# A change to a kernel

A Trainium2 kernel in raw Bass. Each change is traced through the code before it is run; then its result is given, and at the end why.

## The inputs

The reference program's inputs, by name, type and shape:

~~~text
L0_attn_hidden_states: float32 [2, 512, 256]
L0_attn_Wq: float32 [256, 2048]
L0_attn_Wk: float32 [256, 2048]
L0_attn_Wv: float32 [256, 2048]
L0_attn_Wo: float32 [2048, 256]
L0_attn_bo: float32 [256]
L0_ffn_router_w: float32 [256, 8]
L0_ffn_gate_w: float32 [8, 256, 256]
L0_ffn_up_w: float32 [8, 256, 256]
L0_ffn_down_w: float32 [8, 256, 256]
L0_ffn_shared_gate_w: float32 [256, 256]
L0_ffn_shared_up_w: float32 [256, 256]
L0_ffn_shared_down_w: float32 [256, 256]
L1_attn_Wqkv: float32 [256, 384]
L1_attn_bqkv: float32 [384]
L1_attn_Wo: float32 [256, 256]
L1_attn_bo: float32 [256]
L1_ffn_router_w: float32 [256, 8]
L1_ffn_gate_w: float32 [8, 256, 256]
L1_ffn_up_w: float32 [8, 256, 256]
L1_ffn_down_w: float32 [8, 256, 256]
L1_ffn_shared_gate_w: float32 [256, 256]
L1_ffn_shared_up_w: float32 [256, 256]
L1_ffn_shared_down_w: float32 [256, 256]
~~~

## The kernel

This version passes the check below. Parts that the changes do not touch are left out, as marked.

~~~python
from contextlib import ExitStack
import concourse.bass as bass
from concourse import mybir
F32 = mybir.dt.float32
F32R = mybir.dt.float32r
BF16 = mybir.dt.bfloat16
I32 = mybir.dt.int32
U32 = mybir.dt.uint32
ALU = mybir.AluOpType
ACT = mybir.ActivationFunctionType
AX = mybir.AxisListType
P = 128
B, S, D = 2, 512, 256
NT = B * S // P
TB = S // P
KC = D // P
EPS = 1e-5
INNER = 2048
SL = 512
NS = INNER // SL
CH = SL // P
HC = 64
E, F = 8, 256
FC = F // P
NR = NT + E - 1
NSF = 4
NU = NT + NR
def routed(u):
    return u - NSF if NSF <= u < NSF + NR else None
def shared_tile(u):
    return u if u < NSF else u - NR
NQ, NKV, HD = 32, 8, 8
GH = NQ // NKV
QKV = HD * (NQ + 2 * NKV)
KEND = HD * (NQ + NKV)
HW = 64
MAXAT = 6 * HD
VW = 32
NG = B * NKV
SCALE = float(1.0 / HD ** 0.5)
def build(nc, a, out, phases=4):
    ctx = ExitStack()
    with ctx:
        def sem(name):
            return ctx.enter_context(nc.semaphore(name))
        arena_at = [0]
        names = {}
        def at(name, shape, dt, where):
            n = 1
            for d in shape[1:]:
                n *= d
            size = n * (2 if dt == BF16 else 4)
            t = nc.alloc_sbuf_tensor_at(name, shape, dt, offset=where[0])
            where[0] += (size + 31) // 32 * 32
            assert where[0] <= LIMIT, (name, where[0], LIMIT, here[0])
            return t
        base = nc.sbuf_base
        LIMIT = nc.sbuf_usable_end
        fence = ctx.enter_context(nc.sbuf_tensor("arena", [P, (LIMIT - base - 256) // 4], F32))
        here = [(base + 31) // 32 * 32]
        x = at("x", [P, NT, D], F32, here)
        in_xn = [here[0]]
        xn = at("xn", [P, NT, D], F32, here)
        in_xT = [here[0]]
        xT = at("xT", [P, KC, B * S], F32, here)
        in_y, l1_in_y = [here[0]], [here[0]]
        y = at("y", [P, NT, D], F32, here)
        ident = at("ident", [P, P], F32, here)
        identb = at("identb", [P, P], BF16, here)
        ones = at("ones", [P, P], F32, here)
        onesb = at("onesb", [P, P], BF16, here)
        below = at("below", [P, P], BF16, here)
        same_head = at("same_head", [P, P], F32, here)
        pick_r = at("pick_r", [P, CH, P], F32R, here)
        up_to = at("up_to", [P, E, E], F32, here)
        rows_at = at("rows_at", [P, NT], F32, here)
        tile_no = at("tile_no", [P, 16], F32, here)
        rank_key = at("rank_key", [P, E], F32, here)
        mhalf = at("mhalf", [P, NT], F32, here)
        stat = at("stat", [P, NT, 6], F32, here)
        mv = at("mv", [P, NT, 2], F32, here)
        var = [at(f"var{i}", [P, NT], F32, here) for i in range(2)]
        nmean = [at(f"nmean{i}", [P, NT], F32, here) for i in range(2)]
        rstd = [at(f"rstd{i}", [P, NT], F32, here) for i in range(2)]
        shift = [at(f"shift{i}", [P, NT], F32, here) for i in range(2)]
        bo0 = at("bo0", [P, D], F32, here)
        bo1 = at("bo1", [P, D], F32, here)
        zeros = at("zeros", [P, D], F32, here)
        router = [at(f"router{l}", [P, KC, 32], F32, here) for l in range(2)]
        shared_gu = at("shared_gu", [P, KC, 2 * F], F32, here)
        shared_d = at("shared_d", [P, FC, D], F32, here)
        l0 = [here[0]]
        xT_hi = at("xT_hi", [P, KC, B * S], F32R, in_xT)
        xT_lo = at("xT_lo", [P, KC, B * S], F32R, in_y)
# ... lines 95 to 106 left out
        kv = [at(f"kv{b}", [P, CH, P], F32, l0) for b in range(B)]
        pick = at("pick", [P, CH, P], F32, in_kv)
        kvo_hi = [at(f"kvo_hi{b}", [P, CH, D], F32R, l0) for b in range(B)]
        kvo_lo = [at(f"kvo_lo{b}", [P, CH, D], F32R, l0) for b in range(B)]
        ksum = at("ksum", [P, SL], F32, in_xn)
        ksum_t = at("ksum_t", [P, 2, SL], F32, l0)
        nk = [at(f"nk{b}", [P, CH * 34], F32, l0) for b in range(B)]
        rec = at("rec", [P, P], F32, in_xn)
        rec_hi = [at(f"rec_hi{b}", [P, SL], F32R, w) for b, w in enumerate((in_xn, l0))]
        rec_lo = [at(f"rec_lo{b}", [P, SL], F32R, w) for b, w in enumerate((in_xn, l0))]
        me = [here[0]]
        w_gu = at("w_gu", [P, E, KC, 2 * F], F32, me)
        in_wd = me[0]
        w_d = at("w_d", [P, E, FC, D], F32, me)
        y_shared = at("y_shared", [P, NT, D], F32, me)
        xg = [at(f"xg{i}", [P, D], F32, me) for i in range(4)]
        xgT = [at(f"xgT{i}", [P, KC, P], F32, me) for i in range(2)]
        sg = [at(f"sg{i}", [P, F], F32, me) for i in range(2)]
        h = [at(f"h{i}", [P, F], F32, me) for i in range(2)]
        hT = [at(f"hT{i}", [P, FC, P], F32, me) for i in range(2)]
        yr = [at(f"yr{i}", [P, D], F32, me) for i in range(4)]
        lgT = at("lgT", [P, 2 * P], F32, me)
# ... lines 129 to 141 left out
        slot = at("slot", [P, NT], U32, me)
# ... lines 143 to 160 left out
        bqkv = at("bqkv", [P, QKV], F32, l1)
        wqkv = at("wqkv", [P, KC, QKV], F32, l1)
        wo1 = at("wo1", [P, KC, D], F32, l1)
# ... lines 164 to 167 left out
        rest, ks = [rest0, rest1], [ks0, ks1]
        qT1 = [at(f"qT1_{i}", [P, 2, S], BF16, l1_in_y) for i in range(2)]
        qT2 = [at(f"qT2_{i}", [P, 2, S], BF16, l1_in_y) for i in range(2)]
        att = xn
        psum = ctx.enter_context(nc.psum_tensor("psum", [P, 8 * 512], F32))
        ps = [psum[:, i * 512:(i + 1) * 512] for i in range(8)]
        sorted_x = [nc.dram_tensor(f"sorted_x{l}", [NR * P, D], F32).ap() for l in range(2)]
        sorted_y = [nc.dram_tensor(f"sorted_y{l}", [NR * P, D], F32).ap() for l in range(2)]
        x_loaded = sem("x_loaded")
        small_loaded = sem("small_loaded")
        consts = sem("consts")
        const_casts = sem("const_casts")
        zeroed = sem("zeroed")
        var_ready, rstd_ready = ([sem(f"{n}_{of}") for of in "xy"] for n in ("var_ready", "rstd_ready"))
        dve_chain = sem("dve_chain")
        xn_ready, xT_made, xT_ready = sem("xn_ready"), sem("xT_made"), sem("xT_ready")
        x_summed = sem("x_summed")
        last_summed = sem("last_summed")
        stored = sem("stored")
        w_loaded = {n: sem(f"w_loaded_{n}") for n in ("k", "q", "v", "o")}
        w_hi_ready, w_lo_ready = ({n: sem(f"w_{p}_{n}") for n in "kq"} for p in ("hi", "lo"))
        split_hi, split_lo, xT_lo_ready = sem("split_hi"), sem("split_lo"), sem("xT_lo_ready")
        product = sem("product")
# ... lines 191 to 199 left out
        def trio(name):
            return [sem(f"{name}{l}") for l in range(2)]
        moe_w, shared_w = trio("moe_w"), trio("shared_w")
        lgT_ready, logits_made, hot_ready, rank_made = trio("lgT_ready"), trio("logits_made"), trio("hot_ready"), trio("rank_made")
        rank_read, logits_read = trio("rank_read"), trio("logits_read")
        slot_ready, expert_ready = trio("slot_ready"), trio("expert_ready")
        best_ready, score_ready, scaled = trio("best_ready"), trio("score_ready"), trio("scaled")
        scattered = trio("scattered")
        xg_loaded = [[sem(f"xg_loaded{l}_{i}") for i in range(4)] for l in range(2)]
        xgT_made, xgT_ready = trio("xgT_made"), trio("xgT_ready")
        gu_made, silu_ready, h_ready = trio("gu_made"), trio("silu_ready"), trio("h_ready")
        hT_made, hT_ready, d_made, yr_ready = trio("hT_made"), trio("hT_ready"), trio("d_made"), trio("yr_ready")
        yr_stored = [[sem(f"yr_stored{l}_{i}") for i in range(4)] for l in range(2)]
        gathered = [[sem(f"gathered{l}_{t}") for t in range(NT)] for l in range(2)]
        qkv_made, qkv_ready, turn_copied = (sem(n) for n in ("qkv_made", "qkv_ready", "turn_copied"))
        q_stacked, k_stacked = trio("q_stacked"), trio("k_stacked")
        ks0_consts, l1_consts, l1_loaded, part_ready = sem("ks0_consts"), sem("l1_consts"), sem("l1_loaded"), sem("part_ready")
        turned = sem("turned")
        s1_made, max_read, max_ready = sem("s1_made"), sem("max_read"), sem("max_ready")
        s2_made, exp_ready = sem("s2_made"), sem("exp_ready")
# ... lines 220 to 223 left out
        def split_mm(o, lhs, rhs, start, stop, **kw):
            nc.tensor.matmul(o, lhs[0], rhs[0], start=start, stop=False, **kw)
            nc.tensor.matmul(o, lhs[0], rhs[1], start=False, stop=False, **kw)
            return nc.tensor.matmul(o, lhs[1], rhs[0], start=False, stop=stop, **kw)
        HEAD = [("Q", 0, j) for j in range(2, CH)] + [("G", 0, c) for c in range(KC)] + [("S", 0, 0)]
        HEAD += [("KV", 0, 0)] + [("G", 1, c) for c in range(KC)] + [("N", 0, 0)]
        HEAD += [("Q", 1, 0), ("Q", 1, 1), ("S", 1, 0), ("Q", 1, 2), ("Q", 1, 3), ("KV", 1, 0), ("N", 1, 0)]
        TAIL = [("BC", 0, 0), ("KVO", 0, 0), ("K+", 0, 0), ("BC", 0, 1), ("KVO", 0, 1), ("K+", 0, 1), ("BC", 0, 2),
# ... lines 232 to 235 left out
        STREAM = [(0, ("K", b, t)) for b in range(B) for t in range(TB)] + [(0, ("Q", 0, j)) for j in range(2)]
# ... lines 237 to 240 left out
        PRODUCTS = [x_ for x_ in STREAM if x_[1][0] != "OUT"]
        BY_ACT = [x_ for x_ in PRODUCTS if x_[1][0] in ("K", "G", "Q", "KVO")]
        BY_DVE = [x_ for x_ in PRODUCTS if x_[1][0] in ("K", "S", "KV", "N", "KVO", "BC")]
        BANKS = 4
        def made(s, n):
            return PRODUCTS.index((s, n)) + 1
        def act_through(s, n):
            return BY_ACT.index((s, n)) + 1
        def dve_through(s, n):
            return BY_DVE.index((s, n)) + 1
        def bank(s, n):
            return ps[PRODUCTS.index((s, n)) % BANKS]
        acc = [[ps[4 + 2 * b + i] for i in range(2)] for b in range(B)]
        NORMS = 8
        def load(eng, dst, src, s):
            return eng.dma_start(dst, src).then_inc(s, 16)
        def sync_program(sp):
# ... lines 258 to 275 left out
                if s:
                    sp.wait_ge(product, made(s - 1, ("KVO", 1, 1)))
                load(sp, stage["o"][:], rows[:, s * CH:(s + 1) * CH, :], w_loaded["o"])
                if s == 1:
                    small_loads(sp)
            for p in range(1, phases):
                if p == 2:
                    load(sp, wqkv[:], a["L1_attn_Wqkv"].rearrange("(c p) n -> p c n", p=P), l1_loaded)
                    load(sp, bqkv[:], a["L1_attn_bqkv"].partition_broadcast(P), l1_loaded)
                    load(sp, wo1[:], a["L1_attn_Wo"].rearrange("(c p) n -> p c n", p=P), l1_loaded)
                else:
                    sp_moe(sp, p // 2)
            for t in range(NT):
                sp.wait_ge(x_summed, (phases - 1) * NT + t + 1)
                sp.dma_start(out.rearrange("b (t p) d -> p (b t) d", p=P)[:, t, :], x[:, t, :]).then_inc(stored, 16)
            sp.wait_ge(stored, 16 * NT)
        def small_loads(sp):
            for dst, name in ((bo0, "L0_attn_bo"), (bo1, "L1_attn_bo")):
                load(sp, dst[:], a[name].partition_broadcast(P), small_loaded)
            sp.wait_ge(consts, N_CONSTS)
            for l in range(2):
                load(sp, router[l][:, :, 0:E], a[f"L{l}_ffn_router_w"].rearrange("(c p) n -> p c n", p=P), small_loaded)
            for l in range(2):
                for i in range(NR):
                    load(sp, sorted_x[l][i * P:(i + 1) * P, :], zeros[:], zeroed)
        SMALL = 16 * 4
        def shared_loads(sp, l):
            pre = f"L{l}_ffn_"
            if l:
                sp.wait_ge(gu_made[0], NU)
                sp.wait_ge(d_made[0], NU)
            for i, n in enumerate(("gate", "up")):
                load(sp, shared_gu[:, :, i * F:(i + 1) * F], a[f"{pre}shared_{n}_w"].rearrange("(c p) f -> p c f", p=P),
                     shared_w[l])
            load(sp, shared_d[:], a[f"{pre}shared_down_w"].rearrange("(c p) f -> p c f", p=P), shared_w[l])
        def sp_moe(sp, l):
            pre = f"L{l}_ffn_"
            shared_loads(sp, l)
            sp.wait_ge(y_ready, (2 * l + 1) * NT)
            for e in range(E):
                for i, n in enumerate(("gate", "up")):
                    load(sp, w_gu[:, e, :, i * F:(i + 1) * F], a[f"{pre}{n}_w"][e].rearrange("(c p) f -> p c f", p=P),
                         moe_w[l])
                load(sp, w_d[:, e], a[f"{pre}down_w"][e].rearrange("(c p) f -> p c f", p=P), moe_w[l])
            sp.wait_ge(scattered[l], 16 * NT)
            def fetch(r):
                if r >= 4:
                    sp.wait_ge(xgT_made[l], r - 3)
                load(sp, xg[r % 4][:], sorted_x[l][r * P:(r + 1) * P, :], xg_loaded[l][r % 4])
            for r in range(NR + 5):
                if r < NR:
                    fetch(r)
                if r >= 5:
                    o = r - 5
                    sp.wait_ge(yr_ready[l], NSF + o + 1)
                    load(sp, sorted_y[l][o * P:(o + 1) * P, :], yr[o % 4][:], yr_stored[l][o % 4])
        N_CONSTS = 13
        def gpsimd_program(pool):
            g = nc.gpsimd
            count = [0]
            def link(ins):
                count[0] += 1
                ins.then_inc(pool_chain, 1)
                pool.wait_ge(pool_chain, count[0])
            def weight_lo(n, s):
                full, hi, lo = {"k": (wk_f, wk_hi, wk_lo), "q": (wq_f, wq_hi, wq_lo)}[n]
                if s:
                    pool.wait_ge(product, made(s - 1, (n.upper(), 1, TB - 1)))
                pool.wait_ge(w_hi_ready[n], s + 1)
                g.tensor_tensor(lo[:], full[:], hi[:].bitcast(F32), ALU.subtract).then_inc(w_lo_ready[n], 1)
            g.memset(zeros[:], 0.0).then_inc(consts, 1)
            g.memset(ones[:], 1.0).then_inc(consts, 1)
            g.memset(mhalf[:], -0.5).then_inc(consts, 1)
            link(g.memset(ident[:], 0.0))
            g.affine_select(out=ident[:], in_=ident[:], compare_op=ALU.not_equal, fill=1.0, base=0,
                            pattern=[[-1, P]], channel_multiplier=1).then_inc(consts, 1)
            for half in range(2):
                pool_rstd(pool, 0, 0, half)
            weight_lo("k", 0)
            weight_lo("q", 0)
            link(g.memset(below[:], 1.0))
            g.affine_select(out=below[:], in_=below[:], compare_op=ALU.is_gt, fill=0.0, base=0,
                            pattern=[[1, P]], channel_multiplier=-1).then_inc(consts, 1)
            link(g.memset(pick[:], 0.0))
            for t in range(TB):
                ins = g.affine_select(out=pick[:], in_=pick[:], compare_op=ALU.not_equal, fill=1.0, base=-32 * t,
                                      pattern=[[-2, CH], [-1, 2], [0, P // 2]], channel_multiplier=1)
                if t < TB - 1:
                    link(ins)
            ins.then_inc(consts, 1)
            link(g.memset(up_to[:], 1.0))
            g.affine_select(out=up_to[:], in_=up_to[:], compare_op=ALU.is_ge, fill=0.0, base=0,
                            pattern=[[1, E], [-1, E]], channel_multiplier=0).then_inc(consts, 1)
            kw = dict(channel_multiplier=0, allow_small_or_imprecise_dtypes=True)
            g.iota(rows_at[:], pattern=[[P, NT]], base=0, **kw).then_inc(consts, 1)
            g.iota(tile_no[:], pattern=[[1, 16]], base=0, **kw).then_inc(consts, 1)
            g.iota(rank_key[:], pattern=[[-1, E]], base=E, **kw).then_inc(consts, 1)
            g.memset(onesb[:], 1.0).then_inc(consts, 1)
            for l in range(2):
                g.memset(router[l][:], 0.0).then_inc(consts, 1)
            pool_l0(pool, link, weight_lo)
            for p in range(1, phases):
                norms = [(1, p - 1, 0), (1, p - 1, 1), (0, p, 0), (0, p, 1)]
                for of, block_, half in norms if p != 3 else [norms[i] for i in (0, 2, 1, 3)]:
                    pool_rstd(pool, of, block_, half)
                if p == 2:
                    pool_l1_loop(pool, link)
                if p != 2:
                    pool_moe(pool, p // 2)
            for half in range(2):
                pool_rstd(pool, 1, phases - 1, half)
        def pool_rstd(pool, of, p, half):
            sl = slice(half * TB, (half + 1) * TB)
            n = 2 * p + half
            pool.wait_ge(consts, 3)
            pool.wait_ge(var_ready[of], 2 * (n + 1))
            nc.gpsimd.tensor_tensor(rstd[of][:, sl], var[of][:, sl], mhalf[:, sl], ALU.pow).then_inc(rstd_ready[of], 1)
            pool.wait_ge(rstd_ready[of], 2 * n + 1)
            nc.gpsimd.tensor_tensor(shift[of][:, sl], nmean[of][:, sl], rstd[of][:, sl],
                                    ALU.mult).then_inc(rstd_ready[of], 1)
        def pool_l1(pool):
            g = nc.gpsimd
            g.memset(vals[:], 0.0).then_inc(l1_consts, 1)
            g.memset(ks[1][:].bitcast(F32), 0.0).then_inc(l1_consts, 1)
            for b in range(B):
                g.memset(qs[b][:, :, :, MAXAT:HW].bitcast(F32), 0.0).then_inc(l1_consts, 1)
            pool.wait_ge(l1_consts, 4)
            for ver in range(2):
                at_ = ver * HW + MAXAT
                g.memset(ks[1][:, :, :, ver, at_:at_ + 3], 1.0).then_inc(l1_consts, 1)
            g.memset(vals[:, :, :, HD:HD + 1], 1.0).then_inc(l1_consts, 1)
        def pool_l0(pool, link, weight_lo):
            g = nc.gpsimd
            for half in range(2):
                sl = slice(half * TB, (half + 1) * TB)
                pool.wait_ge(split_hi, half + 1)
                g.tensor_tensor(xn_lo[:, sl], xn[:, sl], xn_hi[:, sl].bitcast(F32), ALU.subtract).then_inc(split_lo, 1)
            pool.wait_ge(split_lo, 2)
            for b in range(B):
                for zero in (nk[b], rec_hi[b], rec_lo[b]):
                    g.memset(zero[:].bitcast(F32), 0.0).then_inc(rec_zeroed, 1)
            for s in range(NS):
                for b in range(B):
                    pool.wait_ge(dve_done, dve_through(s, ("K", b, TB - 1)))
                    hi, lo = k_hi[b][:].bitcast(F32), k_lo[b][:].bitcast(F32)
                    if s or b:
                        pool.wait_ge(product, made(s, ("S", 0, 0)) if b else made(s - 1, ("S", 1, 0)))
                    link(g.tensor_tensor(ksum_t[:], hi[:, 0:2], hi[:, 2:4], ALU.add))
                    link(g.tensor_tensor(rest_of(lo)[0], lo[:, 0], lo[:, 1], ALU.add))
# ... lines 425 to 429 left out
                    weight_lo("k", s + 1)
                    weight_lo("q", s + 1)
        def rest_of(_):
            return [ksum[:]]
        def pool_moe(pool, l):
            g = nc.gpsimd
            pool.wait_ge(zeroed, 16 * 2 * NR)
            pool.wait_ge(slot_ready[l], 1)
            for t in range(NT):
                pool.wait_ge(scaled[l], t + 1)
                g.indirect_dma_start(sorted_x[l][:, :], bass.IndirectOffsetOnAxis(ap=slot[:, t:t + 1], axis=0),
                                     xn[:, t, :], None).then_inc(scattered[l], 16)
            if l == 0 and phases > 2:
                pool_l1(pool)
            for i in range(4):
                n = len([r for r in range(NR) if r % 4 == i])
                pool.wait_ge(yr_stored[l][i], 16 * n)
            for t in range(NT):
                g.indirect_dma_start(y[:, t, :], None, sorted_y[l][:, :],
                                     bass.IndirectOffsetOnAxis(ap=slot[:, t:t + 1], axis=0)).then_inc(gathered[l][t], 16)
        def vector_program(dve):
            v = nc.vector
            count = [0]
            def link(ins):
                count[0] += 1
                ins.then_inc(dve_chain, 1)
                dve.wait_ge(dve_chain, count[0])
            def mark(ins):
                count[0] += 1
                ins.then_inc(dve_chain, 1)
            def settle():
                dve.wait_ge(dve_chain, count[0])
            dve.wait_ge(consts, 4)
            v.tensor_copy(identb[:], ident[:]).then_inc(const_casts, 1)
            for i in range(2):
                for j in range(2):
                    v.memset(same_head[i * HC:(i + 1) * HC, j * HC:(j + 1) * HC], float(i == j)).then_inc(const_casts, 1)
            def stats(src, half, make=None, y_before=0):
                of = int(src is y)
                tiles = range(half * TB, (half + 1) * TB)
# ... lines 470 to 479 left out
                sl = slice(half * TB, (half + 1) * TB)
                v.tensor_scalar(var[of][:, sl], mv[:, sl, 1], EPS, None, ALU.add).then_inc(var_ready[of], 1)
                v.tensor_scalar(nmean[of][:, sl], mv[:, sl, 0], -1.0, None, ALU.mult).then_inc(var_ready[of], 1)
            def close_y(p, half, make_y):
                stats(y, half, make_y, p * NT)
# ... lines 485 to 498 left out
            def residual(p, make_y):
                if p == 2:
                    close_y(p, 1, make_y)
                    close_x(p, 1)
                else:
                    for half in range(2):
                        close_y(p, half, make_y)
                    for half in range(2):
                        close_x(p, half)
            def turn_lo(i):
                dve.wait_ge(xT_ready, i + 1)
                cols = slice(i * 256, (i + 1) * 256)
                v.tensor_tensor(xT_lo[:, :, cols], ps[4 + i][:].rearrange("p (c n) -> p c n", c=KC),
                                xT_hi[:, :, cols].bitcast(F32), ALU.subtract).then_inc(xT_lo_ready, 1)
# ... lines 513 to 523 left out
            def l0_y(t):
                dve.wait_ge(out_done, t // TB + 1)
                v.tensor_tensor(y[:, t, :], acc[t // TB][t % TB // 2][:, t % 2 * D:(t % 2 + 1) * D], bo0[:],
                                ALU.add).then_inc(y_ready, 1)
# ... lines 528 to 533 left out
            def q_low(s, b, j):
                dve.wait_ge(q_hi_ready, (s * B + b) * CH + j + 1)
                v.tensor_tensor(q_lo[b][:, j], q[b][:, j], q_hi[b][:, j].bitcast(F32), ALU.subtract).then_inc(q_lo_ready, 1)
# ... lines 537 to 583 left out
        def dve_moe(dve, link, l):
# ... lines 585 to 613 left out
            link(v.tensor_reduce(slot_f[:], place[:], AX.X, ALU.add))
            v.tensor_copy(slot[:], slot_f[:]).then_inc(slot_ready[l], 1)
            dve.wait_ge(score_ready[l], 1)
            for t in range(NT):
                v.tensor_scalar(xn[:, t, :], xn[:, t, :], score[:, t:t + 1], None, ALU.mult).then_inc(scaled[l], 1)
            link(v.tensor_tensor(past[:], tile_no[:].unsqueeze(2).to_broadcast([P, 16, E]),
                                 tiles_end[:].unsqueeze(1).to_broadcast([P, 16, E]), ALU.is_ge))
# ... lines 621 to 623 left out
            for i in range(NU + 2):
# ... lines 625 to 629 left out
                if i >= 2:
# ... lines 631 to 633 left out
                    if r is not None and r >= 4:
                        dve.wait_ge(yr_stored[l][r % 4], 16 * (r // 4))
                    dst = y_shared[:, shared_tile(u), :] if r is None else yr[r % 4][:]
                    v.tensor_copy(dst, ps[6 + u % 2][:, 0:D]).then_inc(yr_ready[l], 1)
            dve.wait_ge(yr_ready[l], NU)
            def moe_y(t):
                dve.wait_ge(gathered[l][t], 16)
                v.tensor_tensor(y[:, t, :], y[:, t, :], y_shared[:, t, :], ALU.add).then_inc(y_ready, 1)
            return moe_y
        def scalar_program(act):
            def turn(p, i):
                act.wait_ge(xT_made, 4 * p + i + 1)
                cols = slice(i * 256, (i + 1) * 256)
                dst = xT_hi if p == 0 else xT
                nc.scalar.activation(dst[:, :, cols], ps[i if p else 4 + i][:].rearrange("p (c n) -> p c n", c=KC),
                                     ACT.Copy).then_inc(xT_ready, 1)
            def weight_hi(n, s):
                full, hi = {"k": (wk_f, wk_hi), "q": (wq_f, wq_hi)}[n]
                if s:
                    act.wait_ge(product, made(s - 1, (n.upper(), 1, TB - 1)))
                    act.wait_ge(w_lo_ready[n], s)
                act.wait_ge(w_loaded[n], 16 * (s + 1))
                nc.scalar.activation(hi[:], full[:], ACT.Copy).then_inc(w_hi_ready[n], 1)
            def normalise(p):
                for half in range(2):
                    if p == 0 and half == 1:
                        weight_hi("k", 0)
                    act.wait_ge(rstd_ready[0], 2 * (2 * p + half + 1))
                    for t in range(half * TB, (half + 1) * TB):
                        nc.scalar.activation(xn[:, t, :], x[:, t, :], ACT.Identity, bias=shift[0][:, t:t + 1],
                                             scale=rstd[0][:, t:t + 1]).then_inc(xn_ready, 1)
                    turn(p, 2 * half)
                    turn(p, 2 * half + 1)
            def complete(p):
                for t in range(NT):
                    if p == phases - 1:
                        act.wait_ge(last_summed, t + 1)
                        act.wait_ge(rstd_ready[1], 2 * (2 * p + t // TB + 1))
                    nc.scalar.activation(x[:, t, :], x[:, t, :], ACT.Identity,
                                         bias=shift[1][:, t:t + 1]).then_inc(x_summed, 1)
            normalise(0)
            weight_hi("q", 0)
            for s, n in PRODUCTS:
                kind, b, i = n
                pt = bank(s, n)
                if (s, n) in BY_ACT:
# ... lines 680 to 686 left out
                    elif kind == "Q":
                        if s:
                            act.wait_ge(q_lo_ready, ((s - 1) * B + b) * CH + i + 1)
                        nc.scalar.activation(q[b][:, i], pt[:], ACT.Relu).then_inc(act_done, 1)
                    else:
# ... lines 692 to 700 left out
            for p in range(1, phases):
# ... lines 702 to 704 left out
                    act_l1(act)
                else:
                    act_moe(act, p // 2)
                if p == 1 and phases > 2:
                    act.wait_ge(gu_made[0], NU)
                    nc.scalar.activation(ks0[:].bitcast(F32).rearrange("p t g v n -> p (t g v n)").rearrange(
                        "p (r d) -> p r d", d=D), zeros[:].unsqueeze(1).to_broadcast([P, TB * NKV * P // D, D]),
                        ACT.Copy).then_inc(ks0_consts, 1)
                    act.wait_ge(ks0_consts, 1)
                    for ver in range(2):
                        at_ = ver * HW + MAXAT
                        nc.scalar.activation(ks0[:, :, :, ver, at_:at_ + 3], ones[:, 0:TB * NKV * 3].rearrange(
                            "p (t g i) -> p t g i", t=TB, g=NKV), ACT.Copy).then_inc(ks0_consts, 1)
            complete(phases - 1)
        def act_moe(act, l):
            act.wait_ge(best_ready[l], 1)
            nc.scalar.activation(score[:], best[:], ACT.Sigmoid).then_inc(score_ready[l], 1)
            for i in range(-2, NU + 1):
# ... lines 723 to 735 left out
                if 0 <= r < NR:
                    act.wait_ge(xgT_made[l], r + 1)
                    if r >= 2:
                        act.wait_ge(gu_made[l], i + 1)
                    nc.scalar.activation(xgT[r % 2][:], ps[r % 2][:, 0:D].rearrange("p (c n) -> p c n", c=KC),
                                         ACT.Copy).then_inc(xgT_ready[l], 1)
        def tensor_program(pe):
            mm = nc.tensor.matmul
            def turn_x(p):
                if p == 0:
                    pe.wait_ge(consts, 4)
                for i in range(4):
                    for t in (2 * i, 2 * i + 1):
                        pe.wait_ge(xn_ready, NT * p + t + 1)
                        for c in range(KC):
                            last = nc.tensor.transpose(ps[i if p else 4 + i][:, c * 256 + t % 2 * P:c * 256 + (t % 2 + 1) * P],
                                                       xn[:, t, c * P:(c + 1) * P], ident[:])
                    last.then_inc(xT_made, 1)
# ... lines 754 to 761 left out
        def pe_l0(pe):
            mm = nc.tensor.matmul
            def out_mm(s, b, t, j):
                o = acc[b][t // 2][:, t % 2 * D:(t % 2 + 1) * D]
                tok = slice(t * P, (t + 1) * P)
                return split_mm(o, (q_hi[b][:, j, tok], q_lo[b][:, j, tok]), (kvo_hi[b][:, j], kvo_lo[b][:, j]),
                                start=(s == 0 and j == 0 and t % 2 == 0), stop=(s == NS - 1 and j == CH - 1),
                                skip_group_check=True)
            for s, n in STREAM:
                kind, b, i = n
                if kind == "OUT":
                    if i % 2 == 0:
                        pe.wait_ge(dve_done, dve_through(s, ("KVO", b, i // 2)))
                    pe.wait_ge(q_lo_ready, (s * B + b) * CH + i + 1)
                    for t in range(TB):
                        last = out_mm(s, b, t, i)
# ... lines 778 to 823 left out
                elif kind == "N":
                    pe.wait_ge(dve_done, dve_through(s, ("S", b, 0)))
                    pe.wait_ge(act_done, act_through(s, ("Q", b, CH - 1)))
                    for j in range(CH):
                        for t in range(TB):
# ... lines 829 to 841 left out
        def pe_moe(pe, l):
# ... lines 843 to 856 left out
            def ranks():
                pe.wait_ge(hot_ready[l], 1)
                for t in range(NT):
                    o = ps[7][:, t * E:(t + 1) * E]
                    for j in range(t):
                        mm(o, onesb[:], hot[:, j], start=(j == 0), stop=False)
                    mm(o, below[:], hot[:, t], start=(t == 0), stop=True)
                for j in range(NT):
                    last = mm(ps[7][:, NT * E:(NT + 1) * E], onesb[:], hot[:, j], start=(j == 0), stop=(j == NT - 1))
                last.then_inc(rank_made[l], 1)
# ... lines 867 to 885 left out
            def turn_h(u):
                pe.wait_ge(h_ready[l], u + 1)
                if u >= 2:
                    pe.wait_ge(hT_ready[l], u - 1)
                for c in range(FC):
                    last = nc.tensor.transpose(ps[4 + u % 2][:, c * P:(c + 1) * P], h[u % 2][:, c * P:(c + 1) * P], ident[:])
                last.then_inc(hT_made[l], 1)
            def turn_rows(r):
                pe.wait_ge(xg_loaded[l][r % 4], 16 * (r // 4 + 1))
                if r >= 2:
                    pe.wait_ge(xgT_ready[l], r - 1)
                for c in range(KC):
                    last = nc.tensor.transpose(ps[r % 2][:, c * P:(c + 1) * P], xg[r % 4][:, c * P:(c + 1) * P], ident[:])
                last.then_inc(xgT_made[l], 1)
            def down(u):
                r = routed(u)
                pe.wait_ge(hT_ready[l], u + 1)
                if u == 0:
                    pe.wait_ge(logits_read[l], 1)
                elif u == 1:
                    pe.wait_ge(rank_read[l], 1)
                else:
                    pe.wait_ge(yr_ready[l], u - 1)
                for c in range(FC):
                    w = shared_d[:, c] if r is None else w_d[:, bass.ds(experts[r], 1), c, :]
                    last = mm(ps[6 + u % 2][:, 0:D], hT[u % 2][:, c], w, start=(c == 0), stop=(c == FC - 1))
                last.then_inc(d_made[l], 1)
# ... lines 913 to 929 left out
        STEPS = NG * TB
        LAG = 7
        PROJ_AT = STEPS + 1
        PROJ_BANK = [ps[2 + t % 2] for t in range(TB)] + ps[TB:NT]
        QKV_BANK = (4, 5, 6, 0, 1, 2, 3, 4)
# ... lines 935 to 948 left out
        END = STEPS + 12
        FIRST = [("k", 0, t) for t in range(TB)] + [("q1", 0, 0)]
        TURNS = FIRST + [x_ for c_ in range(END) for x_ in turns_at(c_)]
        BY_READER = {"act": [x_ for x_ in TURNS if x_[0] != "o"], "dve": [x_ for x_ in TURNS if x_[0] == "o"]}
        def turn_no(what):
            return TURNS.index(what) + 1
        def turn_bank(n):
            return ps[(7, 5, 6, 7, 5)[n] if n < len(FIRST) else 7]
        LAST_IN_BANK = {3: 0, 4: 1, 5: 3}
        def wait_read(eng, what):
            if what[0] == "o":
                eng.wait_ge(att_ready, BY_READER["dve"].index(what) + 1)
            else:
                eng.wait_ge(turn_copied, BY_READER["act"].index(what) + 1)
        def act_l1(act):
            def copy_turn(what):
                kind, b, i = what
                act.wait_ge(turned, turn_no(what))
                turned_ = turn_bank(TURNS.index(what)).bitcast(BF16)
                if kind == "k":
                    half, t = i // TB, i % TB
                    dst, src = kT[b][:, half * 4:half * 4 + 4, :, t * P:(t + 1) * P], turned_.rearrange(
                        "p (g w n) -> p g w n", g=4, w=2)
                else:
                    dst, src = (qT1 if kind == "q1" else qT2)[i % 2][:], turned_.rearrange("p (i n) -> p i n", i=2)
                nc.scalar.activation(dst, src, ACT.Copy).then_inc(turn_copied, 1)
            def query_stack(hh, i):
                act.wait_ge(part_ready, 3 * hh + i + 1)
                for t in range(TB):
                    stack_queries(nc.scalar, 0, t, i, HALVES[hh]).then_inc(q_stacked[0], 1)
# ... lines 979 to 1002 left out
        HALVES = (slice(0, NQ // 2), slice(NQ // 2, NQ))
        QUERY_AT = ((0, 3), (3, 2), (5, 1))
        def stack_queries(eng, b, t, i, heads=slice(0, NQ)):
            at_, n = QUERY_AT[i]
            nh = heads.stop - heads.start
            dst = qs[b][:, t, heads, at_ * HD:(at_ + n) * HD].rearrange("p h (n d) -> p h n d", d=HD)
            src = part[b][i][:, t, heads.start * HD:heads.stop * HD].rearrange(
                "p (h d) -> p h d", d=HD).unsqueeze(2).to_broadcast([P, nh, n, HD])
            if eng is nc.scalar:
                return eng.activation(dst, src, ACT.Copy)
            return eng.tensor_copy(dst, src)
        def stack_keys(eng, b, ver, at_, i):
            return eng.tensor_copy(ks[b][:, :, :, ver, ver * HW + at_ * HD:ver * HW + (at_ + 1) * HD],
                                   part[b][i][:, :, NQ * HD:].rearrange("p t (g d) -> p t g d", d=HD))
        KEY_PARTS = (0, 1, 2, 0, 1, 0)
# ... lines 1018 to 1020 left out
            def split(k, tiles, cols):
                i = k // 2
                src = qkv[:, b * TB + tiles.start:b * TB + tiles.stop, cols] if i == 0 else rest[b][i - 1][:, tiles, cols]
                if k % 2 == 0:
                    link(g.tensor_copy(part[b][i][:, tiles, cols], src))
                else:
                    link(g.tensor_tensor(rest[b][i][:, tiles, cols], src, part[b][i][:, tiles, cols], ALU.subtract))
# ... lines 1028 to 1100 left out
            def scores2(d, i):
                n, kc = d // TB, d % TB
                b, g = n // NKV, n % NKV
                if kc == 0 and i == 0:
                    wait_read(pe, ("q2", 0, n))
                for ver in range(2):
                    k = d * GH + 2 * i + ver
                    if k >= 2:
                        pe.wait_ge(exp_ready, k - 1)
                    mm(ps[4 + ver], kT[b][:, g, ver, kc * P:(kc + 1) * P], qT2[n % 2][:, i, :], start=True,
                       stop=True).then_inc(s2_made, 1)
            def weigh(d):
                n, kc = d // TB, d % TB
                b, g = n // NKV, n % NKV
                pe.wait_ge(exp_ready, (d + 1) * GH)
                if kc == 0 and n:
                    pe.wait_ge(oT_ready, n)
                for j in range(GH):
                    last = mm(ps[6][j * VW:(j + 1) * VW, :], vals[:, b * TB + kc, g, :], pr[d % 3][:, j],
                              start=(kc == 0), stop=(kc == TB - 1), skip_group_check=True)
                last.then_inc(av_done, 1)
# ... lines 1122 to 1134 left out
            def project(t):
                if t < TB:
                    pe.wait_ge(att0_copied, t + 1)
                    if t >= 2:
                        pe.wait_ge(y_ready, 2 * NT + t - 1)
                else:
                    pe.wait_ge(att1_copied, t - TB + 1)
                for c in range(KC):
                    last = mm(PROJ_BANK[t][:, 0:D], xT[:, c, t * P:(t + 1) * P], wo1[:, c],
                              start=(c == 0), stop=(c == KC - 1))
                last.then_inc(proj_made, 1)
# ... lines 1146 to 1175 left out
            def take(t):
                dve.wait_ge(qkv_made, t + 1)
                v.tensor_tensor(qkv[:, t, :], ps[QKV_BANK[t]][:, 0:QKV], bqkv[:], ALU.add).then_inc(qkv_ready, 1)
# ... lines 1179 to 1193 left out
            def query_step(hh, k):
                i, cols = k // 2, slice(HALVES[hh].start * HD, HALVES[hh].stop * HD)
                src = qkv[:, 0:TB, cols] if i == 0 else rest[0][i - 1][:, :, cols]
                if k % 2 == 0:
                    v.tensor_copy(part[0][i][:, :, cols], src).then_inc(part_ready, 1)
                    dve.wait_ge(part_ready, 3 * hh + i + 1)
                else:
                    link(v.tensor_tensor(rest[0][i][:, :, cols], src, part[0][i][:, :, cols], ALU.subtract))
# ... lines 1202 to 1208 left out
            def maximum(c, i):
                n, t = c // TB, c % TB
                dve.wait_ge(s1_made, 2 * c + i + 1)
                if t == 0 and n >= 2:
                    dve.wait_ge(max_ready, n - 1)
                v.tensor_reduce(mx[n % 2][:, t, 2 * i:2 * i + 2], psum[:, i * 1024:(i + 1) * 1024].rearrange(
                    "p (h n) -> p h n", h=2), AX.X, ALU.max, negate=True).then_inc(max_read, 1)
# ... lines 1216 to 1228 left out
            def l1_y(t):
                dve.wait_ge(proj_made, t + 1)
                v.tensor_tensor(y[:, t, :], PROJ_BANK[t][:, 0:D], bo1[:], ALU.add).then_inc(y_ready, 1)
            def copy_att(t):
                dve.wait_ge(attT_made, t + 1)
                v.tensor_copy(xT[:, :, t * P:(t + 1) * P],
                              ps[t % 2][:, 0:D].rearrange("p (c n) -> p c n", c=KC)).then_inc(att0_copied, 1)
# ... lines 1236 to 1257 left out
        def _(eng):
            sync_program(eng)
        @block.gpsimd
        def _(eng):
            gpsimd_program(eng)
        @block.vector
        def _(eng):
            vector_program(eng)
        @block.scalar
        def _(eng):
            scalar_program(eng)
        @block.tensor
        def _(eng):
            tensor_program(eng)
_INS = ['L0_attn_hidden_states', 'L0_attn_Wq', 'L0_attn_Wk', 'L0_attn_Wv', 'L0_attn_Wo', 'L0_attn_bo',
# ... lines 1273 to 1276 left out
def kernel(**inputs):
# ... lines 1278 to 1282 left out
    for name in _INS:
        arr = np.ascontiguousarray(inputs[name])
        arrays[f"in_{name}"] = arr
        args[name] = nc.dram_tensor(f"in_{name}", arr.shape, mybir.dt.from_np(arr.dtype), kind="ExternalInput").ap()
    out = nc.dram_tensor("out_x", (B, S, D), F32, kind="ExternalOutput").ap()
# ... lines 1288 to 1291 left out
~~~

## The check

Each version is built for the chip and then run in the instruction-level simulator with its race detector on. The run must end, and the outputs must be finite and agree with the reference within bounds. A version can fail by a data race, a semaphore race, a deadlock, NaN or inf, wrong values, a read of memory that it has not written, or a refusal by the build. The simulator fills memory that was never written with NaN and refuses most reads of bytes that still belong to an earlier tile.

## Change 1, to the kernel above

~~~diff
--- before.py
+++ after.py
@@ -23,7 +23,8 @@
 E, F = 8, 256
 FC = F // P
 NR = NT + E - 1
-NSF = 4
+NSF = 6
+NXG = 8
 NU = NT + NR
 def routed(u):
     return u - NSF if NSF <= u < NSF + NR else None
@@ -60,7 +61,8 @@
         here = [(base + 31) // 32 * 32]
         x = at("x", [P, NT, D], F32, here)
         in_xn = [here[0]]
-        xn = at("xn", [P, NT, D], F32, here)
+        xn_id = at("xn_id", [P, NT, D + 1], F32, here)
+        xn = xn_id[:, :, 0:D]
         in_xT = [here[0]]
         xT = at("xT", [P, KC, B * S], F32, here)
         in_y, l1_in_y = [here[0]], [here[0]]
@@ -75,6 +77,7 @@
         up_to = at("up_to", [P, E, E], F32, here)
         rows_at = at("rows_at", [P, NT], F32, here)
         tile_no = at("tile_no", [P, 16], F32, here)
+        pad_no = at("pad_no", [P, NR], U32, here)
         rank_key = at("rank_key", [P, E], F32, here)
         mhalf = at("mhalf", [P, NT], F32, here)
         stat = at("stat", [P, NT, 6], F32, here)
@@ -110,7 +113,7 @@
         kvo_lo = [at(f"kvo_lo{b}", [P, CH, D], F32R, l0) for b in range(B)]
         ksum = at("ksum", [P, SL], F32, in_xn)
         ksum_t = at("ksum_t", [P, 2, SL], F32, l0)
-        nk = [at(f"nk{b}", [P, CH * 34], F32, l0) for b in range(B)]
+        nk = [at(f"nk{b}", [P, CH * 34], F32, in_xn) for b in range(B)]
         rec = at("rec", [P, P], F32, in_xn)
         rec_hi = [at(f"rec_hi{b}", [P, SL], F32R, w) for b, w in enumerate((in_xn, l0))]
         rec_lo = [at(f"rec_lo{b}", [P, SL], F32R, w) for b, w in enumerate((in_xn, l0))]
@@ -119,7 +122,7 @@
         in_wd = me[0]
         w_d = at("w_d", [P, E, FC, D], F32, me)
         y_shared = at("y_shared", [P, NT, D], F32, me)
-        xg = [at(f"xg{i}", [P, D], F32, me) for i in range(4)]
+        xg = [at(f"xg{i}", [P, D + 1], F32, me) for i in range(NXG)]
         xgT = [at(f"xgT{i}", [P, KC, P], F32, me) for i in range(2)]
         sg = [at(f"sg{i}", [P, F], F32, me) for i in range(2)]
         h = [at(f"h{i}", [P, F], F32, me) for i in range(2)]
@@ -171,8 +174,8 @@
         att = xn
         psum = ctx.enter_context(nc.psum_tensor("psum", [P, 8 * 512], F32))
         ps = [psum[:, i * 512:(i + 1) * 512] for i in range(8)]
-        sorted_x = [nc.dram_tensor(f"sorted_x{l}", [NR * P, D], F32).ap() for l in range(2)]
-        sorted_y = [nc.dram_tensor(f"sorted_y{l}", [NR * P, D], F32).ap() for l in range(2)]
+        sorted_x = [nc.dram_tensor(f"sorted_x{l}", [NR * P, D + 1], F32).ap() for l in range(2)]
+        routed_y = [nc.dram_tensor(f"routed_y{l}", [NR + B * S, D], F32).ap() for l in range(2)]
         x_loaded = sem("x_loaded")
         small_loaded = sem("small_loaded")
         consts = sem("consts")
@@ -181,6 +184,7 @@
         var_ready, rstd_ready = ([sem(f"{n}_{of}") for of in "xy"] for n in ("var_ready", "rstd_ready"))
         dve_chain = sem("dve_chain")
         xn_ready, xT_made, xT_ready = sem("xn_ready"), sem("xT_made"), sem("xT_ready")
+        numbered = sem("numbered")
         x_summed = sem("x_summed")
         last_summed = sem("last_summed")
         stored = sem("stored")
@@ -205,12 +209,12 @@
         slot_ready, expert_ready = trio("slot_ready"), trio("expert_ready")
         best_ready, score_ready, scaled = trio("best_ready"), trio("score_ready"), trio("scaled")
         scattered = trio("scattered")
-        xg_loaded = [[sem(f"xg_loaded{l}_{i}") for i in range(4)] for l in range(2)]
+        xg_loaded = [[sem(f"xg_loaded{l}_{i}") for i in range(NXG)] for l in range(2)]
         xgT_made, xgT_ready = trio("xgT_made"), trio("xgT_ready")
         gu_made, silu_ready, h_ready = trio("gu_made"), trio("silu_ready"), trio("h_ready")
         hT_made, hT_ready, d_made, yr_ready = trio("hT_made"), trio("hT_ready"), trio("d_made"), trio("yr_ready")
         yr_stored = [[sem(f"yr_stored{l}_{i}") for i in range(4)] for l in range(2)]
-        gathered = [[sem(f"gathered{l}_{t}") for t in range(NT)] for l in range(2)]
+        gathered = [[sem(f"gathered{l}_{t}") for t in range(0, NT, 2)] for l in range(2)]
         qkv_made, qkv_ready, turn_copied = (sem(n) for n in ("qkv_made", "qkv_ready", "turn_copied"))
         q_stacked, k_stacked = trio("q_stacked"), trio("k_stacked")
         ks0_consts, l1_consts, l1_loaded, part_ready = sem("ks0_consts"), sem("l1_consts"), sem("l1_loaded"), sem("part_ready")
@@ -279,11 +283,7 @@
                 if s == 1:
                     small_loads(sp)
             for p in range(1, phases):
-                if p == 2:
-                    load(sp, wqkv[:], a["L1_attn_Wqkv"].rearrange("(c p) n -> p c n", p=P), l1_loaded)
-                    load(sp, bqkv[:], a["L1_attn_bqkv"].partition_broadcast(P), l1_loaded)
-                    load(sp, wo1[:], a["L1_attn_Wo"].rearrange("(c p) n -> p c n", p=P), l1_loaded)
-                else:
+                if p != 2:
                     sp_moe(sp, p // 2)
             for t in range(NT):
                 sp.wait_ge(x_summed, (phases - 1) * NT + t + 1)
@@ -297,7 +297,9 @@
                 load(sp, router[l][:, :, 0:E], a[f"L{l}_ffn_router_w"].rearrange("(c p) n -> p c n", p=P), small_loaded)
             for l in range(2):
                 for i in range(NR):
-                    load(sp, sorted_x[l][i * P:(i + 1) * P, :], zeros[:], zeroed)
+                    load(sp, sorted_x[l][i * P:(i + 1) * P, 0:D], zeros[:], zeroed)
+                sp.dma_start(sorted_x[l].rearrange("(r p) d -> p r d", p=P)[:, :, D:D + 1],
+                             pad_no[:].bitcast(F32).unsqueeze(2), allow_slow_non_contiguous=True).then_inc(zeroed, 16)
         SMALL = 16 * 4
         def shared_loads(sp, l):
             pre = f"L{l}_ffn_"
@@ -319,17 +321,21 @@
                 load(sp, w_d[:, e], a[f"{pre}down_w"][e].rearrange("(c p) f -> p c f", p=P), moe_w[l])
             sp.wait_ge(scattered[l], 16 * NT)
             def fetch(r):
-                if r >= 4:
-                    sp.wait_ge(xgT_made[l], r - 3)
-                load(sp, xg[r % 4][:], sorted_x[l][r * P:(r + 1) * P, :], xg_loaded[l][r % 4])
-            for r in range(NR + 5):
-                if r < NR:
-                    fetch(r)
-                if r >= 5:
-                    o = r - 5
-                    sp.wait_ge(yr_ready[l], NSF + o + 1)
-                    load(sp, sorted_y[l][o * P:(o + 1) * P, :], yr[o % 4][:], yr_stored[l][o % 4])
-        N_CONSTS = 13
+                if r >= NXG:
+                    sp.wait_ge(yr_stored[l][(r - NXG) % 4], 16 * ((r - NXG) // 4 + 1))
+                load(sp, xg[r % NXG][:], sorted_x[l][r * P:(r + 1) * P, :], xg_loaded[l][r % NXG])
+            for r in range(NR):
+                fetch(r)
+            if l == 0 and phases > 2:
+                load(sp, wqkv[:], a["L1_attn_Wqkv"].rearrange("(c p) n -> p c n", p=P), l1_loaded)
+                load(sp, bqkv[:], a["L1_attn_bqkv"].partition_broadcast(P), l1_loaded)
+                load(sp, wo1[:], a["L1_attn_Wo"].rearrange("(c p) n -> p c n", p=P), l1_loaded)
+            for i in range(4):
+                sp.wait_ge(yr_stored[l][i], 16 * len([r for r in range(NR) if r % 4 == i]))
+            rows = routed_y[l][NR:, :].rearrange("(t p) d -> p t d", p=P)
+            for t in range(0, NT, 2):
+                load(sp, y[:, t:t + 2, :], rows[:, t:t + 2, :], gathered[l][t // 2])
+        N_CONSTS = 14
         def gpsimd_program(pool):
             g = nc.gpsimd
             count = [0]
@@ -369,6 +375,7 @@
             kw = dict(channel_multiplier=0, allow_small_or_imprecise_dtypes=True)
             g.iota(rows_at[:], pattern=[[P, NT]], base=0, **kw).then_inc(consts, 1)
             g.iota(tile_no[:], pattern=[[1, 16]], base=0, **kw).then_inc(consts, 1)
+            g.iota(pad_no[:], pattern=[[1, NR]], base=0, channel_multiplier=0).then_inc(consts, 1)
             g.iota(rank_key[:], pattern=[[-1, E]], base=E, **kw).then_inc(consts, 1)
             g.memset(onesb[:], 1.0).then_inc(consts, 1)
             for l in range(2):
@@ -433,20 +440,21 @@
             return [ksum[:]]
         def pool_moe(pool, l):
             g = nc.gpsimd
-            pool.wait_ge(zeroed, 16 * 2 * NR)
+            g.iota(xn_id[:, :, D:D + 1].bitcast(U32), pattern=[[P, NT], [0, 1]], base=NR,
+                   channel_multiplier=1).then_inc(numbered, 1)
+            pool.wait_ge(numbered, l + 1)
+            pool.wait_ge(zeroed, 16 * 2 * (NR + 1))
             pool.wait_ge(slot_ready[l], 1)
             for t in range(NT):
                 pool.wait_ge(scaled[l], t + 1)
                 g.indirect_dma_start(sorted_x[l][:, :], bass.IndirectOffsetOnAxis(ap=slot[:, t:t + 1], axis=0),
-                                     xn[:, t, :], None).then_inc(scattered[l], 16)
+                                     xn_id[:, t, :], None).then_inc(scattered[l], 16)
             if l == 0 and phases > 2:
                 pool_l1(pool)
-            for i in range(4):
-                n = len([r for r in range(NR) if r % 4 == i])
-                pool.wait_ge(yr_stored[l][i], 16 * n)
-            for t in range(NT):
-                g.indirect_dma_start(y[:, t, :], None, sorted_y[l][:, :],
-                                     bass.IndirectOffsetOnAxis(ap=slot[:, t:t + 1], axis=0)).then_inc(gathered[l][t], 16)
+            for r in range(NR):
+                pool.wait_ge(yr_ready[l], NSF + r + 1)
+                g.indirect_dma_start(routed_y[l][:, :], bass.IndirectOffsetOnAxis(
+                    ap=xg[r % NXG][:, D:D + 1].bitcast(U32), axis=0), yr[r % 4][:], None).then_inc(yr_stored[l][r % 4], 16)
         def vector_program(dve):
             v = nc.vector
             count = [0]
@@ -637,7 +645,8 @@
                     v.tensor_copy(dst, ps[6 + u % 2][:, 0:D]).then_inc(yr_ready[l], 1)
             dve.wait_ge(yr_ready[l], NU)
             def moe_y(t):
-                dve.wait_ge(gathered[l][t], 16)
+                if t % 2 == 0:
+                    dve.wait_ge(gathered[l][t // 2], 16)
                 v.tensor_tensor(y[:, t, :], y[:, t, :], y_shared[:, t, :], ALU.add).then_inc(y_ready, 1)
             return moe_y
         def scalar_program(act):
@@ -891,11 +900,11 @@
                     last = nc.tensor.transpose(ps[4 + u % 2][:, c * P:(c + 1) * P], h[u % 2][:, c * P:(c + 1) * P], ident[:])
                 last.then_inc(hT_made[l], 1)
             def turn_rows(r):
-                pe.wait_ge(xg_loaded[l][r % 4], 16 * (r // 4 + 1))
+                pe.wait_ge(xg_loaded[l][r % NXG], 16 * (r // NXG + 1))
                 if r >= 2:
                     pe.wait_ge(xgT_ready[l], r - 1)
                 for c in range(KC):
-                    last = nc.tensor.transpose(ps[r % 2][:, c * P:(c + 1) * P], xg[r % 4][:, c * P:(c + 1) * P], ident[:])
+                    last = nc.tensor.transpose(ps[r % 2][:, c * P:(c + 1) * P], xg[r % NXG][:, c * P:(c + 1) * P], ident[:])
                 last.then_inc(xgT_made[l], 1)
             def down(u):
                 r = routed(u)
~~~

### Trace

1. Hunks in order.
 - `NSF` goes from 4 to 6, and `NXG = 8` is new.
 - `xn` becomes a view of `xn_id` `[P, NT, D+1]`.
 - `pad_no` is new.
 - `nk` moves from cursor `l0` to `in_xn`.
 - `xg` becomes 8 buffers of 257 floats.
 - `sorted_x` rows widen to 257. `routed_y` `[NR + B*S, D]` replaces `sorted_y`.
 - `numbered` is new, `xg_loaded` has 8 per layer, and `gathered` has one per tile pair.
 - SP loads the layer-1 weights inside `sp_moe(0)`, writes pad numbers into `sorted_x`, no longer stores `yr`, and loads `y` with plain DMAs.
 - `N_CONSTS` is 14, with an added iota.
 - Pool writes row numbers and scatters `yr` by an index read from `xg`.
 - DVE waits on `gathered` at even tiles. PE indexes `xg` by `NXG`.

2. Unit numbering. NT=8, so NR=15 and NU=23. Units 0..5 are shared, 6..20 are routed r=0..14, and 21 and 22 give `shared_tile` 6 and 7. All 8 shared tiles are covered once. `yr_ready` for routed r reaches 6+r+1, which is what Pool waits for. How hidden parts of `act_moe`, `dve_moe` and `pe_moe` derive r is not printed. The printed wait `gu_made[l], i + 1` with `r >= 2` fits r = i+2-NSF.

3. Is `xn` still usable everywhere as an access pattern? Printed uses are `xn[:, t, :]`, `xn[:, sl]` and `xn[:, t, c*P:(c+1)*P]`. `ps[i]` is likewise a view that is indexed again, so the form is supported. No printed use of `xn` or `att` merges t with d. Partition remains dim 0; the row step is 257 floats, and 4-byte alignment holds.

4. Does `in_xn` still fit? `xn_id` takes 8*257*4 = 8224 bytes, a multiple of 32. Printed overlays are `ksum` 0..2048, two `nk` of 136*4=544 to 3136, `rec` to 3648, `rec_hi[0]` to 5696 and `rec_lo[0]` to 7744. That leaves 480 bytes before `xT`. Lines 95 to 106 are not printed, so a further `in_xn` user cannot be excluded, but no printed line shows one.

5. Does zeroing `nk` in this place meet a read of `xn`? Pool does its own subtractions of both halves, then `pool.wait_ge(split_lo, 2)`, then the memsets. The old `rec_hi[0]` and `rec_lo[0]` covered bytes 2560..6656, tiles 2 to 6. The new set reaches from tile 1's end (2048) to tile 7 (from 7196). Tile 7 is turned in the same group as tile 6: `last.then_inc(xT_made, 1)` comes once per pair. Any wait that covers PE's read of tile 6 therefore covers tile 7. Tile 1 is turned earlier than tile 2. The place of the wait that links `split_hi` to those turns is in unprinted lines.
 Later, `nk` dies with the N products. The next writer of those bytes is normalise(1), behind `rstd_ready`, which follows all of layer 0's outputs.

6. Constants. Increments: zeros, ones, mhalf, ident (4), below 5, pick 6, up_to 7, rows_at 8, tile_no 9, pad_no 10, rank_key 11, onesb 12, two routers 14. This equals `N_CONSTS = 14`. Printed partial waits of 3 and 4 precede the insertion. SP reads `pad_no` after `sp.wait_ge(consts, N_CONSTS)`.

7. Filling `sorted_x`. Each layer has 15 zero loads plus one pad DMA, hence 16*2*16 = 512, matching `16 * 2 * (NR + 1)`. The zero loads write columns 0..255 and the pad DMA writes column 256, so bytes are disjoint. The pad DMA's sides are both `[128, 15, 1]` floats. Its partition dimension is outermost, with 15 one-element runs per partition: about 120 per engine, far below the 65,535 the Trainium skill's DMA page allows. It is a same-dtype copy, so SP may issue it.

8. Row numbers. The iota writes NR + 128t + p into column D. It follows `pool_rstd` of both halves of block p on x, so layer 0's overlays in those bytes are finished. ACT may be normalising tiles at the same time, but only bytes 0..1023 of each 1028-byte row. `w_gu` halves are already loaded by unordered, interleaved DMAs, so interleaved disjoint bytes are distinguished. `pool.wait_ge(numbered, l + 1)` precedes the scatter. For l=1, layer 0's scatter reads finished via `scattered`, the fetches, and the whole `yr` chain Pool waited on.

9. The scatter to `routed_y`. Slots holding a token carry 15 + token; empty slots in tile r carry r. Two different tiles never name the same row: pads use 0..14 by tile, tokens 15..1038. The shape has 15+1024 = 1039 rows, so bounds hold.
 Within one tile many pads name row r. The skill's DMA page requires unique indices because only one repeated write lands. Here that loss falls on row r below NR, which `routed_y[l][NR:, :]` never reads, so no value is lost. Whether the detector compares elements within one DMA is not stated by the Trainium skill.

10. `xg` lifetime. fetch(0..7) are free. fetch(8) waits `yr_stored[0] >= 16`, row tile 0 scattered. fetch(11) waits `yr_stored[3] >= 16`. fetch(14) waits `yr_stored[2] >= 32`, row tile 6. The scatter reads both `yr` and the index column, and its completion also implies the transposes were done. Pool sees the loaded index through PE's `xg_loaded` wait and the chain to `yr_ready`. PE for r=8 waits 16*(8//8+1)=32 on `xg_loaded[0]`; the second load is issued only after the first was consumed.

11. Can `yr_stored[i]` be met by mixed increments? Scatter r+4 needs `yr_ready` for r+4, and DVE writes that only after `yr_stored[r % 4] >= 16 * (r // 4)`. One DMA per semaphore is in flight. Final counts are 64, 64, 64, 48, as SP's `len(...)` gives.

12. Deadlock? SP blocked in fetch(8) needs Pool's scatter 0. Pool reaches it after the token scatters, then `pool_l1`, whose only wait is its own `l1_consts`. Routed unit 0 needs weights SP already issued. Eight tiles are resident, ahead of the printed two-deep turning. The chain advances. Removed SP waits on `yr_ready` are replaced by Pool's; removed waits on `xgT_made` are implied by the stronger `yr_stored`.

13. Loading `y`. SP writes tile pairs after all scatters. Earlier DVE reads of `y` precede DVE's `yr_ready` increments, which Pool waited for before the scatters. The row order `(t p)` matches 128t + p. `moe_y(1)` relies on DVE's wait at `moe_y(0)`; DVE's tiles are taken by half, even first. `gathered` gets 16 from one DMA.

14. The moved layer-1 loads. Formerly SP had passed `yr_ready` for the last routed tile before loading `wqkv`, `bqkv` and `wo1`; now it has only passed row tile 6's store. Would these bytes overlie `w_gu` or `w_d`, still read for later tiles? They lie on cursor `l1`, whose start is in lines 143 to 160, not printed. ACT's wait `gu_made[0], NU` before writing `ks0` shows some layer-1 storage overlies expert buffers, while `pool_l1` writes `vals`, `ks[1]` and `qs` with no such wait, so storage outside them exists as well. The printed lines do not place `l1` over expert weights. This stays open, and is the main doubt.

15. Space. `me` grows by 8*1056 - 4*1024 = 4352 bytes and the fixed part by 96; `l0` loses 1088. The total cannot be formed from the printed lines.

16. Weighing. No printed line yields a certain fault. The riskiest new access is the scatter with its index inside `xg`, closed by the `yr_stored` wait in `fetch` and by DVE's `16 * (r // 4)` wait. Remaining doubts, in the order met, are space, the unseen `in_xn` users and the early `wqkv` load. The forecast is that the version passes; a data race on the layer-1 weights would be the likeliest failure.

Verdict before the run: it passes the check (chance of passing: 76 in 100).

### Result

The version passed the check.

## Why change 1 passed

A near version failed with a data race:

~~~text
RaceCondition: Single-core race (core 0)
WRITE(routed_y0) without proper synchronization with prior op WRITE(routed_y0) that updates yr_stored0_0 to 16, but this WRITE only waited on yr_stored0_0 >= 0. Both are SDMA packets (numbered per (queue, engine) ring, over the whole run, in the order their producers registered them): prior is packets on SWDGE queue 0 (qPoolDynamic) engines 8,9,10,11,12,13,14,15 (#8 on engine 0); current is packets on SWDGE queue 0 (qPoolDynamic) engines 4,5,6,7,8,9,10,11,12,13,14,15 (#10 on engine 0): the two DMAs spray these bytes over their engines differently (or the simulator does not know which engine mo [cut]
[cut]
~~~

From that version to this one (the hunks that bear on the fault; one other is left out):

~~~diff
--- before.py
+++ after.py
@@ -78,4 +78,5 @@
         rows_at = at("rows_at", [P, NT], F32, here)
         tile_no = at("tile_no", [P, 16], F32, here)
+        pad_no = at("pad_no", [P, NR], U32, here)
         rank_key = at("rank_key", [P, E], F32, here)
         mhalf = at("mhalf", [P, NT], F32, here)
@@ -88,5 +89,5 @@
         bo0 = at("bo0", [P, D], F32, here)
         bo1 = at("bo1", [P, D], F32, here)
-        zeros = at("zeros", [P, D + 1], F32, here)
+        zeros = at("zeros", [P, D], F32, here)
         router = [at(f"router{l}", [P, KC, 32], F32, here) for l in range(2)]
         shared_gu = at("shared_gu", [P, KC, 2 * F], F32, here)
@@ -175,5 +176,5 @@
         ps = [psum[:, i * 512:(i + 1) * 512] for i in range(8)]
         sorted_x = [nc.dram_tensor(f"sorted_x{l}", [NR * P, D + 1], F32).ap() for l in range(2)]
-        routed_y = [nc.dram_tensor(f"routed_y{l}", [1 + B * S, D], F32).ap() for l in range(2)]
+        routed_y = [nc.dram_tensor(f"routed_y{l}", [NR + B * S, D], F32).ap() for l in range(2)]
         x_loaded = sem("x_loaded")
         small_loaded = sem("small_loaded")
@@ -297,5 +298,7 @@
             for l in range(2):
                 for i in range(NR):
-                    load(sp, sorted_x[l][i * P:(i + 1) * P, :], zeros[:], zeroed)
+                    load(sp, sorted_x[l][i * P:(i + 1) * P, 0:D], zeros[:], zeroed)
+                sp.dma_start(sorted_x[l].rearrange("(r p) d -> p r d", p=P)[:, :, D:D + 1],
+                             pad_no[:].bitcast(F32).unsqueeze(2), allow_slow_non_contiguous=True).then_inc(zeroed, 16)
         SMALL = 16 * 4
         def shared_loads(sp, l):
@@ -330,8 +333,8 @@
             for i in range(4):
                 sp.wait_ge(yr_stored[l][i], 16 * len([r for r in range(NR) if r % 4 == i]))
-            rows = routed_y[l][1:, :].rearrange("(t p) d -> p t d", p=P)
+            rows = routed_y[l][NR:, :].rearrange("(t p) d -> p t d", p=P)
             for t in range(0, NT, 2):
                 load(sp, y[:, t:t + 2, :], rows[:, t:t + 2, :], gathered[l][t // 2])
-        N_CONSTS = 13
+        N_CONSTS = 14
         def gpsimd_program(pool):
             g = nc.gpsimd
@@ -373,4 +376,5 @@
             g.iota(rows_at[:], pattern=[[P, NT]], base=0, **kw).then_inc(consts, 1)
             g.iota(tile_no[:], pattern=[[1, 16]], base=0, **kw).then_inc(consts, 1)
+            g.iota(pad_no[:], pattern=[[1, NR]], base=0, channel_multiplier=0).then_inc(consts, 1)
             g.iota(rank_key[:], pattern=[[-1, E]], base=E, **kw).then_inc(consts, 1)
             g.memset(onesb[:], 1.0).then_inc(consts, 1)
@@ -437,8 +441,8 @@
         def pool_moe(pool, l):
             g = nc.gpsimd
-            g.iota(xn_id[:, :, D:D + 1].bitcast(U32), pattern=[[P, NT], [0, 1]], base=1,
+            g.iota(xn_id[:, :, D:D + 1].bitcast(U32), pattern=[[P, NT], [0, 1]], base=NR,
                    channel_multiplier=1).then_inc(numbered, 1)
             pool.wait_ge(numbered, l + 1)
-            pool.wait_ge(zeroed, 16 * 2 * NR)
+            pool.wait_ge(zeroed, 16 * 2 * (NR + 1))
             pool.wait_ge(slot_ready[l], 1)
             for t in range(NT):
~~~

The place where it could most easily break is the scatter into `routed_y`, where several DMAs run with no completion wait between them. Pool issues r=1 after waiting only on `yr_ready`; DVE makes it wait on `yr_stored` only for r >= 4, so scatters 0 to 3 can be in flight together. The rule, from the DMA page and the message, is that the writes of two DMAs on one queue are unordered without a completion wait, so the bytes they write must differ.

`pad_no`, filled by `pattern=[[1, NR]], base=0`, gives each row tile its own pad row, 0 to 14. `base=NR` puts tokens at 15 to 1038 in `[NR + B * S, D]`.

In the near version `zeros[:]`, D + 1 wide, filled the index column with 0, so the pads of every tile named row 0, and tokens started at `base=1`. The message's pair is two writes of `routed_y0`: the prior brings `yr_stored0_0` to 16, which is r=0, and the current waited for 0. The current is likely r=1, 2 or 3, since r=4 is held by DVE's wait.

Row 0 lay outside `routed_y[l][1:, :]`, so wrong output from it is unlikely (its outputs are not shown). Repeats inside one DMA remain in this version and were not reported.

The trace in hindsight. The forecast was right. Step 9 decided it: "Two different tiles never name the same row", with pads 0..14, tokens 15..1038 and 1039 rows, all of which recount. Step 16 ranked the index lifetime inside `xg` as riskiest; the near version's failure was the shared pad row that step 9 had closed. Recounted, three steps slip without moving the verdict. Step 5 names normalise(1) as the next writer of the `nk` bytes, but by step 4's offsets bytes 2052 to 2055 and 3080 to 3083 are column D of tiles 1 and 2, which only step 8's iota writes; Pool issues it after the `var_ready` waits of `pool_rstd`, so it too follows layer 0. Step 11 quotes `16 * (r // 4)` with the code's r, the later tile; for scatter r+4 the count is 16 * (r // 4 + 1). Step 16 says its doubts stand in the order met, but space, listed first, was met last, in step 15.

Steps 2, 4, 5, 14 and 15 rested partly on left-out lines; the form `r = i+2-NSF` in step 2 is a guess. The pass settles for the simulator the doubts on space, unseen `in_xn` users, repeats within one scatter and the early `wqkv` load. Space apart, it settles none of them for the chip.

To carry over. When a scatter sends padding rows to a dump row, check whether two scatters that no completion wait separates can name the same row, even a row nobody reads.
